# Modulation-head product in the gated layer: high and low weight halves packed into one stationary operand, partial rows summed across ScalarE and VectorE

A Trainium2 kernel in raw Bass, reviewed for correctness before it was run.

## The reference

~~~python
import numpy as np
import jax
import jax.numpy as jnp
def _softmax(x, axis=-1):
    return jax.nn.softmax(x, axis=axis)
def _gelu(x):
    return jax.nn.gelu(x, approximate=True)
def _silu(x):
    return jax.nn.silu(x)
def _sigmoid(x):
    return jax.nn.sigmoid(x)
def _layernorm(x, axis=-1, eps=1e-05):
    m = jnp.mean(x, axis=axis, keepdims=True)
    v = jnp.var(x, axis=axis, keepdims=True)
    return (x - m) / jnp.sqrt(v + eps)
def _scatter_add(tgt, idx, src, axis=0):
    return tgt.at[idx].add(src)
def _segment_sum(src, seg, n):
    return jax.ops.segment_sum(src, seg, n)
kernel_name = 'mk_cond_resid_d4_seqx_r2_a95349'
def setup_inputs(seed: int=0):
    np.random.seed(seed)
    _w = jnp.asarray
    def _rec_inputs():
        import jax
        import jax.numpy as jnp
        _rk = jax.random.key(seed)
        x = 7.22e-05 + 1 * jax.random.normal(jax.random.fold_in(_rk, 1), (2, 2048, 512), jnp.float32)
        _lenS = 2048 - jax.random.randint(jax.random.fold_in(_rk, 7), (2,), 0, max(1, 2048 // 4) + 1, jnp.int32)
        _lenS2 = 2048 - jax.random.randint(jax.random.fold_in(_rk, 8), (2,), 0, max(1, 2048 // 4) + 1, jnp.int32)
        condB_tauraws = -5.74692 + 0.777674 * jax.random.normal(jax.random.fold_in(_rk, 11), (2,), jnp.float32)
        cond_256 = -0.000235209 + 0.019331 * jax.random.normal(jax.random.fold_in(_rk, 12), (2, 128), jnp.float32)
        condB_bn2 = jnp.zeros((2,), jnp.float32)
        cond_1024 = -4.10585e-05 + 0.0199478 * jax.random.normal(jax.random.fold_in(_rk, 14), (2, 512), jnp.float32)
        itok_B_0_30 = jax.random.randint(jax.random.fold_in(_rk, 15), (2,), 0, 31, jnp.int32)
        itok_B_0_8 = jax.random.randint(jax.random.fold_in(_rk, 16), (2,), 0, 9, jnp.int32)
        itok_B_0_7 = jax.random.randint(jax.random.fold_in(_rk, 17), (2,), 0, 8, jnp.int32)
        return (x, condB_tauraws, cond_256, condB_bn2, cond_1024, itok_B_0_30, itok_B_0_8, itok_B_0_7)
    x, condB_tauraws, cond_256, condB_bn2, cond_1024, itok_B_0_30, itok_B_0_8, itok_B_0_7 = _rec_inputs()
    def _L0_cond_setup():
        import jax, jax.numpy as jnp
        import numpy as np
        import math
        B, T, E, D = (4, 1024, 512, 4)
        def _tau_init(t):
            a = 0.1 ** (1.0 / max(t - 1, 1))
            tt = -math.log(max(a, 1e-10))
            return math.log(math.exp(tt) - 1 + 1e-10)
        def causal_ema(b, tau_raw):
            alpha = jnp.exp(-jax.nn.softplus(tau_raw)).astype(b.dtype)
            def step(h, bt):
                h = alpha * h + bt
                return (h, h)
            h0 = jnp.zeros((b.shape[0], b.shape[2]), b.dtype)
            _, hs = jax.lax.scan(step, h0, jnp.swapaxes(b, 0, 1))
            return jnp.swapaxes(hs, 0, 1)
        key = jax.random.key(seed)
        ks = jax.random.split(key, 10)
        s = 0.02
        return {'x': jax.random.normal(ks[0], (B, T, E), jnp.float32), 'tau_ctx': jnp.float32(_tau_init(max(T // 2, 4))), 'tau_raws': jnp.array([_tau_init(max(T // 2 ** i, 2)) for i in range(D)], jnp.float32), 'Wg': jax.random.normal(ks[1], (E, 2 * E), jnp.float32) * s, 'bg': jnp.full((E,), -0.5, jnp.float32), 'Wn1': jax.random.normal(ks[2], (E // 4, E), jnp.float32) * s, 'bn1': jnp.zeros((E // 4,), jnp.float32), 'Wn2': jax.random.normal(ks[3], (D, E // 4), jnp.float32) * s, 'bn2': jnp.zeros((D,), jnp.float32), 'blend': jax.random.normal(ks[4], (D, E), jnp.float32) * s, 'Wsoma': jax.random.normal(ks[5], (E, E), jnp.float32) * s, 'bsoma': jnp.zeros((E,), jnp.float32), 'Wtemp': jax.random.normal(ks[6], (E, E), jnp.float32) * s, 'btemp': jnp.zeros((E,), jnp.float32), 'Wout': jax.random.normal(ks[7], (E, E), jnp.float32) * s, 'gamma': jnp.ones((E,), jnp.float32), 'beta': jnp.zeros((E,), jnp.float32)}
    _L0_cond_all = _L0_cond_setup()
    _L0_cond_in = {k: v for k, v in _L0_cond_all.items() if k in ('tau_ctx', 'Wg', 'bg', 'Wn1', 'bn1', 'Wsoma', 'bsoma', 'Wtemp', 'btemp', 'Wout', 'gamma', 'beta')}
    del _L0_cond_all
    def _L1_cond_setup():
        import jax, jax.numpy as jnp
        import numpy as np
        C, I, O = (32, 512, 512)
        B, T = (64, 256)
        key = jax.random.key(seed)
        kx, kc, kw, kb = jax.random.split(key, 4)
        x = jax.random.normal(kx, (B, T, I), dtype=jnp.float32)
        cat_ids = jax.random.randint(kc, (B,), 0, C)
        W = 0.02 * jax.random.normal(kw, (C, I, O), dtype=jnp.float32)
        b = jnp.zeros((C, O), dtype=jnp.float32)
        return {'x': x, 'cat_ids': cat_ids, 'W': W, 'b': b}
    _L1_cond_all = _L1_cond_setup()
    _L1_cond_in = {k: v for k, v in _L1_cond_all.items() if k in ('W', 'b')}
    del _L1_cond_all
    def _L2_cond_setup():
        import jax, jax.numpy as jnp
        import numpy as np
        LN_EPS = 1e-05
        key = jax.random.key(seed)
        ks = jax.random.split(key, 8)
        B, S, H, A, L = (32, 1024, 512, 128, 10)
        return {'hidden_states': jax.random.normal(ks[0], (B, S, H), dtype=jnp.float32), 'language_ids': jax.random.randint(ks[1], (B,), 0, L, dtype=jnp.int64), 'W1': jax.random.normal(ks[2], (L, H, A), dtype=jnp.float32) * (1.0 / np.sqrt(H)), 'b1': jnp.zeros((L, A), dtype=jnp.float32), 'W2': jax.random.normal(ks[3], (L, A, H), dtype=jnp.float32) * (1.0 / np.sqrt(A)), 'b2': jnp.zeros((L, H), dtype=jnp.float32), 'gamma': jnp.ones((L, H), dtype=jnp.float32), 'beta': jnp.zeros((L, H), dtype=jnp.float32)}
    _L2_cond_all = _L2_cond_setup()
    _L2_cond_in = {k: v for k, v in _L2_cond_all.items() if k in ('W1', 'b1', 'W2', 'b2', 'gamma', 'beta')}
    del _L2_cond_all
    def _L3_cond_setup():
        import jax, jax.numpy as jnp
        import numpy as np
        S, O, H = (8, 512, 512)
        B, N = (32, 256)
        key = jax.random.key(seed)
        k1, k2, k3, k4 = jax.random.split(key, 4)
        x = jax.random.normal(k1, (B, N, H), dtype=jnp.float32)
        subject_id = jax.random.randint(k2, (B,), 0, S)
        wbound = jnp.sqrt(2.0 / 6.0) * jnp.sqrt(3.0 / H)
        weight = jax.random.uniform(k3, (S, O, H), minval=-wbound, maxval=wbound, dtype=jnp.float32)
        bbound = 1.0 / jnp.sqrt(H)
        bias = jax.random.uniform(k4, (S, O), minval=-bbound, maxval=bbound, dtype=jnp.float32)
        return {'x': x, 'subject_id': subject_id, 'weight': weight, 'bias': bias}
    _L3_cond_all = _L3_cond_setup()
    _L3_cond_in = {k: v for k, v in _L3_cond_all.items() if k in ('weight', 'bias')}
    del _L3_cond_all
    return {'x': x, 'condB_tauraws': condB_tauraws, 'cond_256': cond_256, 'condB_bn2': condB_bn2, 'cond_1024': cond_1024, 'itok_B_0_30': itok_B_0_30, 'itok_B_0_8': itok_B_0_8, 'itok_B_0_7': itok_B_0_7, 'L0_cond_tau_ctx': _L0_cond_in['tau_ctx'], 'L0_cond_Wg': _L0_cond_in['Wg'], 'L0_cond_bg': _L0_cond_in['bg'], 'L0_cond_Wn1': _L0_cond_in['Wn1'], 'L0_cond_bn1': _L0_cond_in['bn1'], 'L0_cond_Wsoma': _L0_cond_in['Wsoma'], 'L0_cond_bsoma': _L0_cond_in['bsoma'], 'L0_cond_Wtemp': _L0_cond_in['Wtemp'], 'L0_cond_btemp': _L0_cond_in['btemp'], 'L0_cond_Wout': _L0_cond_in['Wout'], 'L0_cond_gamma': _L0_cond_in['gamma'], 'L0_cond_beta': _L0_cond_in['beta'], 'L1_cond_W': _L1_cond_in['W'], 'L1_cond_b': _L1_cond_in['b'], 'L2_cond_W1': _L2_cond_in['W1'], 'L2_cond_b1': _L2_cond_in['b1'], 'L2_cond_W2': _L2_cond_in['W2'], 'L2_cond_b2': _L2_cond_in['b2'], 'L2_cond_gamma': _L2_cond_in['gamma'], 'L2_cond_beta': _L2_cond_in['beta'], 'L3_cond_weight': _L3_cond_in['weight'], 'L3_cond_bias': _L3_cond_in['bias']}
def reference(x, condB_tauraws, cond_256, condB_bn2, cond_1024, itok_B_0_30, itok_B_0_8, itok_B_0_7, L0_cond_tau_ctx, L0_cond_Wg, L0_cond_bg, L0_cond_Wn1, L0_cond_bn1, L0_cond_Wsoma, L0_cond_bsoma, L0_cond_Wtemp, L0_cond_btemp, L0_cond_Wout, L0_cond_gamma, L0_cond_beta, L1_cond_W, L1_cond_b, L2_cond_W1, L2_cond_b1, L2_cond_W2, L2_cond_b2, L2_cond_gamma, L2_cond_beta, L3_cond_weight, L3_cond_bias):
    import jax
    import jax.numpy as jnp
    def _L0_cond_ref(x, tau_ctx, tau_raws, Wg, bg, Wn1, bn1, Wn2, bn2, blend, Wsoma, bsoma, Wtemp, btemp, Wout, gamma, beta):
        import jax, jax.numpy as jnp
        import numpy as np
        import math
        B, T, E, D = (4, 1024, 512, 4)
        def _tau_init(t):
            a = 0.1 ** (1.0 / max(t - 1, 1))
            tt = -math.log(max(a, 1e-10))
            return math.log(math.exp(tt) - 1 + 1e-10)
        def causal_ema(b, tau_raw):
            alpha = jnp.exp(-jax.nn.softplus(tau_raw)).astype(b.dtype)
            def step(h, bt):
                h = alpha * h + bt
                return (h, h)
            h0 = jnp.zeros((b.shape[0], b.shape[2]), b.dtype)
            _, hs = jax.lax.scan(step, h0, jnp.swapaxes(b, 0, 1))
            return jnp.swapaxes(hs, 0, 1)
        ctx = causal_ema(x, tau_ctx)
        gate_in = jnp.concatenate([x, ctx], axis=-1)
        wg = jax.nn.sigmoid(jnp.einsum('btc,ec->bte', gate_in, Wg) + bg)
        gated = x * wg
        h1 = jax.nn.gelu(jnp.einsum('btc,hc->bth', x, Wn1) + bn1, approximate=False)
        mod = 0.5 + jax.nn.sigmoid(jnp.einsum('bth,dh->btd', h1, Wn2) + bn2)
        traces = jax.vmap(lambda tau, m: causal_ema(gated * m[..., None], tau))(tau_raws, jnp.moveaxis(mod, -1, 0))
        blend_w = jax.nn.softmax(blend, axis=0)
        temporal = jnp.einsum('dbtc,dc->btc', traces, blend_w)
        gate = jax.nn.sigmoid(jnp.einsum('btc,ec->bte', temporal, Wtemp) + btemp)
        soma = jax.nn.gelu(jnp.einsum('btc,ec->bte', x, Wsoma) + bsoma, approximate=False)
        out = jnp.einsum('btc,ec->bte', soma * gate, Wout)
        mu = out.mean(-1, keepdims=True)
        var = out.var(-1, keepdims=True)
        return (out - mu) / jnp.sqrt(var + 1e-05) * gamma + beta
    def _L1_cond_ref(x, cat_ids, W, b):
        import jax, jax.numpy as jnp
        import numpy as np
        C, I, O = (32, 512, 512)
        B, T = (64, 256)
        selected_W = W[cat_ids]
        selected_b = b[cat_ids]
        if x.ndim == 2:
            return jnp.einsum('bi,bio->bo', x, selected_W) + selected_b
        return jnp.einsum('bti,bio->bto', x, selected_W) + selected_b[:, None, :]
    def _L2_cond_ref(hidden_states, language_ids, W1, b1, W2, b2, gamma, beta):
        import jax, jax.numpy as jnp
        import numpy as np
        LN_EPS = 1e-05
        w1 = W1[language_ids]
        w2 = W2[language_ids]
        h = jnp.einsum('bsh,bha->bsa', hidden_states, w1) + b1[language_ids][:, None, :]
        h = jax.nn.relu(h)
        adapted = jnp.einsum('bsa,bah->bsh', h, w2) + b2[language_ids][:, None, :]
        x = hidden_states + adapted
        mean = jnp.mean(x, axis=-1, keepdims=True)
        var = jnp.mean(jnp.square(x - mean), axis=-1, keepdims=True)
        normed = (x - mean) * jax.lax.rsqrt(var + LN_EPS)
        return normed * gamma[language_ids][:, None, :] + beta[language_ids][:, None, :]
    def _L3_cond_ref(x, subject_id, weight, bias):
        import jax, jax.numpy as jnp
        import numpy as np
        S, O, H = (8, 512, 512)
        B, N = (32, 256)
        W = weight[subject_id]
        b = bias[subject_id]
        y = jnp.einsum('bnh,boh->bno', x, W) + b[:, None, :]
        return y
    x = x + _L0_cond_ref(x, L0_cond_tau_ctx, condB_tauraws, L0_cond_Wg, L0_cond_bg, L0_cond_Wn1, L0_cond_bn1, cond_256, condB_bn2, cond_1024, L0_cond_Wsoma, L0_cond_bsoma, L0_cond_Wtemp, L0_cond_btemp, L0_cond_Wout, L0_cond_gamma, L0_cond_beta)
    x = x + _L1_cond_ref(x, itok_B_0_30, L1_cond_W, L1_cond_b)
    x = x + _L2_cond_ref(x, itok_B_0_8, L2_cond_W1, L2_cond_b1, L2_cond_W2, L2_cond_b2, L2_cond_gamma, L2_cond_beta)
    x = x + _L3_cond_ref(x, itok_B_0_7, L3_cond_weight, L3_cond_bias)
    return x
_drawn_inputs = setup_inputs
def setup_inputs(seed=0):
    import zlib
    import numpy as np
    out = dict(_drawn_inputs(seed))
    spreads = {'condB_bn2': (0.0, 2.0),
     'L0_cond_bg': (-0.5, 0.6),
     'L0_cond_bn1': (0.0, 0.8),
     'L0_cond_bsoma': (0.0, 0.1),
     'L0_cond_btemp': (0.0, 0.487),
     'L0_cond_gamma': (1.0, 0.2),
     'L0_cond_beta': (0.0, 0.1),
     'L1_cond_b': (0.0, 0.1),
     'L2_cond_b1': (0.0, 0.521),
     'L2_cond_b2': (0.0, 0.371),
     'L2_cond_gamma': (1.0, 0.2),
     'L2_cond_beta': (0.0, 0.1)}
    factors = {'condB_tauraws': 8.0,
     'cond_256': 8.0,
     'cond_1024': 25.058,
     'L0_cond_Wn1': 8.0,
     'L3_cond_bias': 6.316}
    for name, (base, spread) in spreads.items():
        noise = np.random.default_rng([zlib.crc32(name.encode()), seed]).standard_normal(out[name].shape)
        drawn = base * np.exp(spread * noise) if base else spread * noise
        out[name] = jnp.asarray(drawn.astype(out[name].dtype))
    for name, factor in factors.items():
        out[name] = (out[name] * factor).astype(out[name].dtype)
    return out
~~~

## The kernel before

This version passed the check below.

Parts that the change does not touch are left out, as marked.

~~~python
from contextlib import ExitStack
import concourse.bass as bass
from concourse import mybir
P = 128
BLK = 512
ALU = mybir.AluOpType
ACT = mybir.ActivationFunctionType
F32 = mybir.dt.float32
F32R = mybir.dt.float32r
I32 = mybir.dt.int32
U16 = mybir.dt.uint16
EPS = 1e-5
def after(engine, semaphore, count):
    if not isinstance(count, int) or count > 0:
        engine.wait_ge(semaphore, count)
def residual_chain_kernel(nc: bass.Bass, t: dict, out: bass.AP):
    B, SEQ, E = t["x"].shape
    NC = E // P
    NBLK = B * SEQ // BLK
    PER_SEQ = SEQ // BLK
    TILES = BLK // P
    D = t["condB_tauraws"].shape[0]
    H = t["L0_cond_Wn1"].shape[0]
    A = t["L2_cond_W1"].shape[2]
    LAST = NBLK - 1
    BY_TOKEN = NBLK - 2
# ... lines 27 to 30 left out
    n_scratch = nc.dram_tensor("n_scratch", (NBLK, P, TILES, E), F32, kind="Internal").ap()
    xt_scratch = nc.dram_tensor("xt_scratch", (NBLK, P, NC, BLK), F32, kind="Internal").ap()
    mod_rows = nc.dram_tensor("mod_scratch", (D, BLK), F32, kind="Internal").ap()
    with ExitStack() as ctx:
        def sb(name, shape, dt=F32):
            return ctx.enter_context(nc.sbuf_tensor(name, shape, dt))
        def sem(name):
            return ctx.enter_context(nc.semaphore(name))
# ... lines 39 to 47 left out
        gate = sb("gate", [P, 2, BLK])
        t_h, t_l = sb("t_h", [P, NC, BLK], F32R), sb("t_l", [P, NC, BLK], F32R)
        s_h, s_l = sb("s_h", [P, NC, BLK], F32R), sb("s_l", [P, NC, BLK], F32R)
        stage_a = sb("stage_a", [P, 4, E])
        stage_b = sb("stage_b", [P, 4, E])
        tr1, tr0 = stage_b[:, 0:2, :], stage_b[:, 2:4, :]
        ident = sb("ident", [P, P])
        wg_h, wg_l = sb("wg_h", [P, 2 * NC, E], F32R), sb("wg_l", [P, 2 * NC, E], F32R)
        ws_h, ws_l = sb("ws_h", [P, NC, E], F32R), sb("ws_l", [P, NC, E], F32R)
        wt_h, wt_l = sb("wt_h", [P, NC, E], F32R), sb("wt_l", [P, NC, E], F32R)
        wo_h, wo_l = sb("wo_h", [P, NC, E], F32R), sb("wo_l", [P, NC, E], F32R)
        wn1_h, wn1_l = sb("wn1_h", [P, NC, H], F32R), sb("wn1_l", [P, NC, H], F32R)
        wn2_h, wn2_l = sb("wn2_h", [P, D], F32R), sb("wn2_l", [P, D], F32R)
        vectors = [("bn1", "L0_cond_bn1"), ("bsoma", "L0_cond_bsoma"), ("bg", "L0_cond_bg"), ("btemp", "L0_cond_btemp"),
                   ("gamma", "L0_cond_gamma"), ("beta", "L0_cond_beta"), ("blend", "cond_1024"), ("wn2", "cond_256")]
        sizes = [1, NC, NC, NC, NC, NC, D * NC, D]
        firsts = [sum(sizes[:n]) for n in range(len(sizes))]
        ROWS = sum(sizes)
        col_all = sb("col_all", [P, ROWS])
        cols = {n: col_all[:, a:a + s] for (n, _), a, s in zip(vectors, firsts, sizes)}
        col_bn1, col_wn2 = cols["bn1"], cols["wn2"]
        blend = cols["blend"].rearrange("p (d k) -> p d k", d=D)
        col_bn2 = sb("col_bn2", [P, 1])
        col_two = sb("col_two", [P, 1])
        dblend = sb("dblend", [P, D, NC])
# ... lines 73 to 86 left out
        pt = [ctx.enter_context(nc.psum_tensor(f"pt{i}", [P, 512], F32)) for i in range(2)]
        pc = [ctx.enter_context(nc.psum_tensor(f"pc{i}", [P, 512], F32)) for i in range(2)]
        pm = [ctx.enter_context(nc.psum_tensor(f"pm{i}", [P, 512], F32)) for i in range(4)]
        u_bank = [pt[1], pc[0], pc[1], pt[1]]
        v_bank = [pc[0], pc[1], pt[1], pc[0]]
        s_bank = [pc[1], pt[1], pc[0], pc[1]]
        x_in = [sem(f"x_in{s}") for s in range(2)]
        x_turned, x_spread = sem("x_turned"), sem("x_spread")
        n_turned, n_spread = sem("n_turned"), sem("n_spread")
        wout_turned, wout_spread, wout_woven = sem("wout_turned"), sem("wout_spread"), sem("wout_woven")
        first_in = [sem(f"first_in{s}") for s in range(2)]
        mod_out, mod_in = sem("mod_out"), sem("mod_in")
        xt_out, n_out = sem("xt_out"), sem("n_out")
        small_in, wide_in = sem("small_in"), sem("wide_in")
        weight_in = [sem(f"weight_in{n}") for n in range(6)]
        gate_in = [sem(f"gate_in{q}") for q in range(NC)]
        idx_in = sem("idx_in")
        l1_in = [[sem(f"l1_in{b}{half}") for half in range(2)] for b in range(B)]
        l2_in, l3_in = ([sem(f"{n}{b}") for b in range(B)] for n in ("l2_in", "l3_in"))
        lw_in, b3_in = sem("lw_in"), sem("b3_in")
        yn_in, yx_in = sem("yn_in"), sem("yx_in")
        out_done = [sem(f"out_done{s}") for s in range(2)]
        setup_done, setup_v = sem("setup_done"), sem("setup_v")
        consts_v, consts_a = sem("consts_v"), sem("consts_a")
        rows_turned, rows_copied = sem("rows_turned"), sem("rows_copied")
# ... lines 112 to 186 left out
        W_COUNT = [1, 4, 4, 4, 4, 4]
        W_SCALE = [1.0, 1.0, 1.0, 1.0, 1.0, 0.5]
        W_BEFORE = [sum(W_COUNT[:n]) for n in range(6)]
        W_TURNS_BEFORE = [sum(W_COUNT[m] for m in range(n) if m != 3) for n in range(6)]
        BEHIND_U = [[(WGC, [2, 3])], [(WGX, [0, 1])], [(WGX, [2, 3])], []]
        BEHIND_V = [[(WSOMA, [0, 1])], [(WSOMA, [2, 3])], [(WTEMP, [0, 1])], [(WTEMP, [2, 3])]]
# ... lines 193 to 222 left out
        BY_ACT = [(q, a) for q in (2, 3) for a in range(1, 4)]
# ... lines 224 to 532 left out
        def _(pe):
            def product(acc, pairs, start=True, stop=True):
                n = len(pairs)
                for q, (ah, al, bh, bl) in enumerate(pairs):
# ... lines 537 to 539 left out
                return last
            def turn(acc, sources, stop=True):
                for q, src in enumerate(sources):
                    last = nc.tensor.matmul(acc[:, q * P:(q + 1) * P], src, ident[:, :], is_transpose=True,
# ... lines 544 to 573 left out
            def first_products():
# ... lines 575 to 587 left out
                nc.tensor.matmul(pm[0][:, 0:ROWS], h1[0:ROWS, 0:P], ident[0:ROWS, 0:ROWS],
                                 is_transpose=True).then_inc(rows_turned, 1)
            def first_u(m):
                pe.wait_ge(w_hi, W_BEFORE[WGC] + m + 1)
                pe.wait_ge(w_lo, W_BEFORE[WGC] + m + 1)
                if m < 3:
                    pe.wait_ge(xcopy, m + 2)
                else:
                    pe.wait_ge(ctx_scan, 1)
                product(u_bank[m][:, :], of_x(wg_h, wg_l, NC, out_cols(m))).then_inc(u_mm, 1)
            def h1_product(i):
                pe.wait_ge(xcopy, i * TILES + TILES)
                pe.wait_ge(xlo, i * TILES + TILES)
                after(pe, mod_raw, i)
                pairs = of_x(wn1_h, wn1_l, 0, slice(0, H))
                product(pt[0][:, :], pairs).then_inc(h1_mm, 1)
            def u_chunk(i, m):
                if m == 0:
                    after(pe, soma_g, i * NC - 2)
                if m == 1:
                    after(pe, soma_g, i * NC - 1)
                if m == 2:
                    after(pe, soma_g, i * NC)
                if m == 3:
                    pe.wait_ge(ctx_scan, i * NC + 1)
                product(u_bank[m][:, :], of_x(wg_h, wg_l, NC, out_cols(m))).then_inc(u_mm, 1)
            def mod_product(i):
                pe.wait_ge(h1_hi, i + 1)
                pe.wait_ge(h1_lo, i + 1)
                product(pt[0][0:D, :], [(wn2_h[:, :], wn2_l[:, :], h_h[:, :], h_l[:, :])]).then_inc(mod_mm, 1)
            def v_chunk(i, m):
                if m < 3:
                    pe.wait_ge(ctx_scan, i * NC + (m + 2))
                else:
                    pe.wait_ge(z_sum, i * NC + 1)
                product(v_bank[m][:, :], of_x(wg_h, wg_l, 0, out_cols(m))).then_inc(v_mm, 1)
            def soma_chunk(i, m):
                if m < 3:
                    pe.wait_ge(z_sum, i * NC + (m + 2))
                else:
                    pe.wait_ge(soma_g, i * NC + 1)
                product(s_bank[m][:, :], of_x(ws_h, ws_l, 0, out_cols(m))).then_inc(soma_mm, 1)
            def temp_product(j, chunks):
                for c in chunks:
# ... lines 632 to 643 left out
            def out_product(j, k):
# ... lines 645 to 651 left out
                last.then_inc(wo_mm, 1)
            def step_end(i, first=False):
                for m in range(NC):
                    v_chunk(i, m)
# ... lines 656 to 670 left out
            def spin(n):
                for _ in range(n):
                    nc.tensor.matmul(pm[3][:, 0:P], ident[:, :], ident[:, :], is_transpose=True, start=True, stop=True,
                                     skip_group_check=True)
            pe.wait_ge(setup_done, 1)
            spin(10)
            prepare(WN1, [0])
# ... lines 678 to 897 left out
        def _(act):
            def prepare(n, chunks):
                for k in chunks:
# ... lines 901 to 904 left out
                    else:
                        act.wait_ge(w_turned, W_TURNS_BEFORE[n] + k + 1)
                    nc.scalar.activation(hi, w_bank(n, c), ACT.Identity, scale=W_SCALE[n]).then_inc(w_hi, 1)
            def prepare_behind(lists, m):
                for n, chunks in lists[m]:
                    prepare(n, chunks)
            def weave_x(i, c):
# ... lines 912 to 914 left out
                nc.scalar.activation(words16[:, c, :, :], planes16[:, c, :, :].rearrange("p w q -> p q w"),
                                     ACT.Identity).then_inc(x_woven, 1)
            def weave_n(j, c):
                act.wait_ge(n_spread, j * 64 + 64)
                nc.scalar.activation(n_words16[:, c, :, :], planes16[:, c, :, :].rearrange("p w q -> p q w"),
                                     ACT.Identity).then_inc(n_woven, 1)
            def weave_wout(c):
                act.wait_ge(w_turned, W_TURNS_BEFORE[WTEMP] + 4)
                act.wait_ge(wout_spread, 64)
                nc.scalar.activation(n_words16[:, c, :, :], planes16[:, c, :, :].rearrange("p w q -> p q w"),
                                     ACT.Identity).then_inc(wout_woven, 1)
            def wout_hi(c):
                act.wait_ge(wout_woven, c + 1)
                nc.scalar.activation(wo_h[:, c, :], stage_a[:, c, :], ACT.Identity, scale=W_SCALE[WOUT]).then_inc(w_hi, 1)
            def x_hi_part(i, c):
                act.wait_ge(x_woven, i * NC + (c + 1 - NC))
                if c == 0:
                    act.wait_ge(soma_mm, i * NC)
                nc.scalar.activation(x_h[:, c, :], x_t[:, c, :], ACT.Identity).then_inc(xcopy, 1)
            def first_x(k):
                tok = slice(k * P, (k + 1) * P)
                act.wait_ge(tx_done, k + 1)
                src = x_bank(k)[:, :].rearrange("p (c q) -> p c q", c=NC)
                nc.scalar.activation(x_h[:, :, tok], src, ACT.Identity).then_inc(x_high, 1)
            def hidden(i):
                act.wait_ge(h1_mm, i + 1)
                after(act, h1_lo, i)
                after(act, mod_out, i * 16)
                nc.scalar.activation(h1[:, :], pt[0][:, :], ACT.Gelu, bias=col_bn1[:, 0:1]).then_inc(h1_gelu, 1)
                act.wait_ge(h1_gelu, i + 1)
                after(act, mod_mm, i)
                nc.scalar.activation(h_h[:, :], h1[:, :], ACT.Identity).then_inc(h1_hi, 1)
            def gate_tanh(j, m):
                act.wait_ge(wt_mm, j * NC + (m + 1))
# ... lines 949 to 951 left out
            def gated_soma_hi(j, m):
                after(act, wo_mm, j * TILES)
                act.wait_ge(s_prod, j * NC + (m + 1))
                nc.scalar.activation(s_h[:, m, :], gate[:, m % 2, :], ACT.Identity).then_inc(s_hi, 1)
            def gates(j, between=None):
                gate_tanh(j, 0)
                gate_tanh(j, 1)
                gated_soma_hi(j, 0)
                gate_tanh(j, 2)
                gated_soma_hi(j, 1)
                gate_tanh(j, 3)
                if between:
                    between()
                gated_soma_hi(j, 2)
                gated_soma_hi(j, 3)
            def soma_gelu(i, m):
                act.wait_ge(soma_mm, i * NC + (m + 1))
                after(act, s_prod, i * NC + (m - 3))
                nc.scalar.activation(soma[:, m, :], s_bank[m][:, :], ACT.Gelu,
                                     bias=cols["bsoma"][:, m:m + 1]).then_inc(soma_g, 1)
            def mod_tanh(i):
                act.wait_ge(mod_mm, i + 1)
                nc.scalar.activation(h1[0:D, :], pt[0][0:D, :], ACT.Tanh, bias=col_bn2[0:D, 0:1],
                                     scale=0.5).then_inc(mod_raw, 1)
                act.wait_ge(mod_raw, i + 1)
                nc.scalar.activation(h1[0:D, :], h1[0:D, :], ACT.Identity, bias=col_two[0:D, 0:1]).then_inc(mod_t, 1)
            def mod_to_dram(i):
                act.wait_ge(mod_t, i + 1)
                act.dma_start(mod_rows, h1[0:D, :]).then_inc(mod_out, 16)
            def mod_to_all(i):
                act.wait_ge(mod_out, i * 16 + 16)
                act.dma_start(mod[:, :, :], mod_rows.partition_broadcast(P)).then_inc(mod_in, 16)
            def z_tanh(i, m):
                act.wait_ge(z_sum, i * NC + (m + 1))
                nc.scalar.activation(ctx_t[:, m, :], ctx_t[:, m, :], ACT.Tanh, bias=cols["bg"][:, m:m + 1],
                                     scale=0.5).then_inc(z_t, 1)
            def temporal_hi(i, m):
                after(act, wt_mm, i * NC)
                act.wait_ge(blended, i * NC + (m + 1))
                nc.scalar.activation(t_h[:, m, :], tr0[:, m % 2, :], ACT.Identity).then_inc(temp_hi, 1)
            def normalise1(j, k):
                if k == 0:
# ... lines 994 to 997 left out
            def linear_hi(b, chunks):
                for k in chunks:
                    act.wait_ge(l1_eye, b * NC + k + 1)
                    nc.scalar.activation(l1_w(b)[0][:, k, :], l1_raw[b][:, k, :], ACT.Identity).then_inc(l1_hi, 1)
            def traces_part(i, last=False):
                z_tanh(i, 0)
                z_tanh(i, 1)
# ... lines 1005 to 1019 left out
                soma_gelu(i, 1)
                temporal_hi(i, 2)
                for k in range(TILES):
                    normalise1(i - 1, k)
                soma_gelu(i, 2)
                soma_gelu(i, 3)
                temporal_hi(i, 3)
                if not last:
                    for c in range(NC):
                        x_hi_part(i + 1, c)
            def step(i, last=False):
                gates(i - 1, lambda: hidden(i))
                mod_tanh(i)
                mod_to_dram(i)
                weave_n(i - 2, 0)
                weave_n(i - 2, 1)
                mod_to_all(i)
                weave_n(i - 2, 2)
                weave_n(i - 2, 3)
                traces_part(i, last)
            act.wait_ge(setup_v, 4)
            nc.scalar.activation(stats[:, 0, 0:1], keep[:, 0:1], ACT.Gelu)
            prepare(WN1, [0])
            for k in range(TILES):
                first_x(k)
            prepare(WGC, [0])
            prepare(WGC, [1])
            act.wait_ge(rows_turned, 1)
            nc.scalar.activation(col_all[:, :], pm[0][:, 0:ROWS], ACT.Identity).then_inc(rows_copied, 1)
            act.wait_ge(rows_copied, 1)
            hidden(0)
            act.wait_ge(consts_v, 1)
            nc.scalar.activation(alpha[:, :], taus[:, :], ACT.Tanh, scale=-0.5).then_inc(consts_a, 1)
            nc.scalar.activation(w_blend[:, :, :], dblend[:, :, :], ACT.Tanh, scale=0.5).then_inc(consts_a, 1)
            prepare_behind(BEHIND_U, 0)
            mod_tanh(0)
            mod_to_dram(0)
            prepare_behind(BEHIND_U, 1)
            prepare_behind(BEHIND_U, 2)
            mod_to_all(0)
            for m in range(NC):
                z_tanh(0, m)
                prepare_behind(BEHIND_V, m)
            soma_gelu(0, 0)
            weave_x(1, 0)
            weave_x(1, 1)
            soma_gelu(0, 1)
            temporal_hi(0, 0)
            weave_x(1, 2)
            weave_x(1, 3)
            soma_gelu(0, 2)
            soma_gelu(0, 3)
            temporal_hi(0, 1)
            for c in range(NC):
                x_hi_part(1, c)
            hidden(1)
            temporal_hi(0, 2)
            weave_wout(0)
            weave_wout(1)
            temporal_hi(0, 3)
            weave_wout(2)
            weave_wout(3)
            gates(0, lambda: (mod_tanh(1), mod_to_dram(1)))
            mod_to_all(1)
            for c in range(NC):
                wout_hi(c)
            traces_part(1)
            with act.Fori(2, LAST) as i:
                step(i)
            step(LAST, last=True)
            def adapter_hi(b):
                act.wait_ge(l2_in[b], 32)
                for raw, wh, _ in adapter_parts(b):
                    nc.scalar.activation(wh, raw, ACT.Identity).then_inc(l2_hi, 1)
            def subject_hi(b, k, bank):
                act.wait_ge(l3_turned, b * NC + k + 1)
                nc.scalar.activation(l3_w(b)[0][:, k, :], bank[:, :], ACT.Identity).then_inc(l3_hi, 1)
            def y_hi_part(i, c):
                act.wait_ge(y_sum, i * NC + (c + 1))
                if c == 0:
                    after(act, l1_mm, i * NC)
                nc.scalar.activation(x_h[:, c, :], ctx_t[:, c, :], ACT.Identity,
                                     bias=cols["beta"][:, c:c + 1]).then_inc(y_hi, 1)
            def x2_parts(i, m):
                b = i // PER_SEQ
# ... lines 1105 to 1111 left out
                nc.scalar.activation(x2_of(i)[:, m, :], l1_bank(i, m)[:, :], ACT.Identity,
                                     bias=seq["b1b2"][:, b, m:m + 1]).then_inc(x2_hi, 1)
            def x3_hi_part(j, m):
                if j == LAST - 1:
# ... lines 1116 to 1120 left out
                nc.scalar.activation(x3_parts_of(j)[0][:, m, :], x3_of(j)[:, m, :], ACT.Identity,
                                     **bias).then_inc(x3_hi, 1)
            def scale_n2(j, m):
                b = j // PER_SEQ
# ... lines 1125 to 1129 left out
            def relu_part(i):
                act.wait_ge(w1_mm, i + 1)
                after(act, hid_lo, i)
                nc.scalar.activation(h1[:, :], l1_bank(i, 0)[:, :], ACT.Relu,
                                     bias=seq["lb1"][:, i // PER_SEQ, 0:1]).then_inc(relu_done, 1)
                act.wait_ge(relu_done, i + 1)
                after(act, xx_mm, i * TILES)
                nc.scalar.activation(h_h[:, :], h1[:, :], ACT.Identity).then_inc(hid_hi, 1)
            def normalise(j, k):
                act.wait_ge(ln2_rstd, j + 1)
# ... lines 1140 to 1228 left out
        def _(dve):
            def f32(ap):
                return ap.bitcast(F32)
            def prepare(n, chunks):
                for k in chunks:
# ... lines 1234 to 1236 left out
                    nc.vector.scalar_tensor_tensor(lo, w_bank(n, c), W_SCALE[n], f32(hi), ALU.mult,
                                                   ALU.subtract).then_inc(w_lo, 1)
            def prepare_behind(lists, m):
                for n, chunks in lists[m]:
# ... lines 1241 to 1249 left out
            def x_lo_part(k):
                tok = slice(k * P, (k + 1) * P)
                dve.wait_ge(x_high, k + 1)
                src = x_bank(k)[:, :].rearrange("p (c q) -> p c q", c=NC)
                nc.vector.tensor_tensor(x_l[:, :, tok], src, f32(x_h[:, :, tok]), ALU.subtract).then_inc(xlo, 1)
            def x_all_part(k):
                tok = slice(k * P, (k + 1) * P)
                src = x_bank(k)[:, :].rearrange("p (c q) -> p c q", c=NC)
                nc.vector.tensor_copy(x_t[:, :, tok], src).then_inc(xcopy, 1)
            def x_lo_chunk(i, c):
                dve.wait_ge(xcopy, i * NC + (c + 1))
                nc.vector.tensor_tensor(x_l[:, c, :], x_t[:, c, :], f32(x_h[:, c, :]), ALU.subtract).then_inc(xlo, 1)
            def scan_context(i, c):
                dve.wait_ge(u_mm, i * NC + (c + 1))
                if c == 0:
                    after(dve, ctx_carry, i)
                nc.vector.tensor_tensor_scan(ctx_t[:, c, :], alpha[:, 0:1].to_broadcast([P, BLK]), u_bank[c][:, :],
                                             carry[:, 0, c:c + 1], ALU.mult, ALU.add).then_inc(ctx_scan, 1)
            def hidden_lo(i):
                dve.wait_ge(h1_hi, i + 1)
                after(dve, mod_mm, i)
                nc.vector.tensor_tensor(h_l[:, :], h1[:, :], f32(h_h[:, :]), ALU.subtract).then_inc(h1_lo, 1)
            def gate_soma(j, m):
                dve.wait_ge(gate_t, j * NC + (m + 1))
                dve.wait_ge(soma_g, j * NC + (m + 1))
                nc.vector.scalar_tensor_tensor(gate[:, m % 2, :], gate[:, m % 2, :], 1.0, soma[:, m, :],
                                               ALU.add, ALU.mult).then_inc(s_prod, 1)
            def gated_soma_lo(j, m):
                after(dve, wo_mm, j * TILES)
                dve.wait_ge(s_hi, j * NC + (m + 1))
                nc.vector.tensor_tensor(s_l[:, m, :], gate[:, m % 2, :], f32(s_h[:, m, :]),
                                        ALU.subtract).then_inc(s_lo, 1)
            def gates(j, between=None):
                gate_soma(j, 0)
                gate_soma(j, 1)
# ... lines 1285 to 1292 left out
            def gate_sum(i, m):
# ... lines 1294 to 1296 left out
                dve.wait_ge(v_mm, i * NC + (m + 1))
                nc.vector.tensor_tensor(ctx_t[:, m, :], v_bank[m][:, :], ctx_t[:, m, :], ALU.add).then_inc(z_sum, 1)
            def gate_x(i, m):
                dve.wait_ge(z_t, i * NC + (m + 1))
                nc.vector.scalar_tensor_tensor(ctx_t[:, m, :], ctx_t[:, m, :], 1.0, x_t[:, m, :],
                                               ALU.add, ALU.mult).then_inc(gated, 1)
            def modulate(i, m):
                dve.wait_ge(gated, i * NC + (m + 1))
# ... lines 1305 to 1307 left out
                for d, tr in enumerate((tr0, tr1)):
                    nc.vector.scalar_tensor_tensor(tr[:, m % 2, :], mod[:, d, :], w_blend[:, d, m:m + 1],
                                                   ctx_t[:, m, :], ALU.mult, ALU.mult).then_inc(prods, 1)
            def scan_traces(i, m):
                for d, tr in enumerate((tr0, tr1)):
                    dve.wait_ge(prods, i * (D * NC) + (m * D + d + 1))
                    nc.vector.tensor_tensor_scan(tr[:, m % 2, :], alpha[:, 1 + d:2 + d].to_broadcast([P, BLK]),
                                                 tr[:, m % 2, :], carry[:, D - d, m:m + 1], ALU.mult,
                                                 ALU.add).then_inc(traces, 1)
            def blend_traces(i, m):
                dve.wait_ge(traces, i * (D * NC) + (m + 1) * D)
                dve.wait_ge(tr_carry, i * NC + (m + 1))
                nc.vector.tensor_tensor(tr0[:, m % 2, :], tr0[:, m % 2, :], tr1[:, m % 2, :],
                                        ALU.add).then_inc(blended, 1)
            def temporal_lo(i, m):
                after(dve, wt_mm, i * NC)
                dve.wait_ge(temp_hi, i * NC + (m + 1))
                nc.vector.tensor_tensor(t_l[:, m, :], tr0[:, m % 2, :], f32(t_h[:, m, :]),
                                        ALU.subtract).then_inc(temp_lo, 1)
            def norm_stats(j, k):
                dve.wait_ge(wo_mm, j * TILES + (k + 1))
# ... lines 1329 to 1331 left out
                nc.vector.bn_aggr(mv[:, k, :], stats[:, k, :]).then_inc(ln_mv, 1)
            def y_sum_part(i, c, turned=False):
                if c == 0:
                    dve.wait_ge(yx_in, i * 32 + 32)
# ... lines 1336 to 1340 left out
                nc.vector.scalar_tensor_tensor(ctx_t[:, c, :], n, cols["gamma"][:, c:c + 1],
                                               ctx_t[:, c, :], ALU.mult, ALU.add).then_inc(y_sum, 1)
            def first_linear_lo(chunks):
                for k in chunks:
                    dve.wait_ge(l1_hi, k + 1)
                    wh, wl = l1_w(0)
                    nc.vector.tensor_tensor(wl[:, k, :], l1_raw[0][:, k, :], f32(wh[:, k, :]),
                                            ALU.subtract).then_inc(l1_lo, 1)
            def traces_part(i, last=False, first=False):
                gate_sum(i, 0)
                gate_x(i, 0)
# ... lines 1352 to 1382 left out
                if last:
                    y_sum_part(0, 0)
                    y_sum_part(0, 1)
                blend_traces(i, 3)
                if last:
                    first_linear_lo((0, 1))
                temporal_lo(i, 3)
                if not last:
                    for c in range(NC):
                        x_lo_chunk(i + 1, c)
            def step(i, last=False):
                gates(i - 1, lambda: hidden_lo(i))
                for c in range(NC):
                    scan_context(i, c)
                traces_part(i, last)
            nc.vector.memset(keep[:, :], 1.0).then_inc(setup_v, 1)
            nc.vector.memset(carry[:, :, :], 0.0).then_inc(setup_v, 1)
            nc.vector.memset(col_two[:, :], 2.0).then_inc(setup_v, 1)
            dve.wait_ge(setup_v, 3)
            nc.vector.memset(keep[:, 0:1], 0.0).then_inc(setup_v, 1)
            prepare(WN1, [0])
            x_lo_part(0)
            x_all_part(0)
            x_lo_part(1)
            x_lo_part(2)
            x_lo_part(3)
            prepare(WGC, [0])
            x_all_part(1)
            x_all_part(2)
            prepare(WGC, [1])
            x_all_part(3)
            hidden_lo(0)
            dve.wait_ge(rows_copied, 1)
            dve.wait_ge(wide_in, 16 * 3)
            for d in range(D):
                nc.vector.tensor_tensor(dblend[:, d, :], blend[:, d, :], blend[:, 1 - d, :],
                                        ALU.subtract).then_inc(setup_v, 1)
            nc.vector.tensor_scalar(cols["bg"][:, :], cols["bg"][:, :], 0.5, None, ALU.mult).then_inc(setup_v, 1)
            nc.vector.tensor_scalar(cols["btemp"][:, :], cols["btemp"][:, :], 0.5, None, ALU.mult).then_inc(setup_v, 1)
            nc.vector.tensor_scalar(col_bn2[0:D, :], col_bn2[0:D, :], 0.5, None, ALU.mult).then_inc(consts_v, 1)
            dve.wait_ge(consts_a, 2)
            nc.vector.tensor_scalar(alpha[:, :], alpha[:, :], 0.5, 0.5, ALU.mult, ALU.add).then_inc(setup_v, 1)
            nc.vector.tensor_scalar(w_blend[:, :, :], w_blend[:, :, :], 0.125, 0.125, ALU.mult,
                                    ALU.add).then_inc(setup_v, 1)
            dve.wait_ge(setup_v, 8 + D)
            nc.vector.tensor_scalar(wn2_h[:, :], col_wn2[:, :], 1.0, None, ALU.mult).then_inc(setup_v, 1)
            dve.wait_ge(setup_v, 9 + D)
            nc.vector.tensor_tensor(wn2_l[:, :], col_wn2[:, :], f32(wn2_h[:, :]), ALU.subtract).then_inc(consts_v, 1)
            for c in range(NC):
                scan_context(0, c)
                prepare_behind(BEHIND_U, c)
                if c == 2:
                    turn_soma((0, 1))
            turn_soma((2, 3))
            gate_sum(0, 0)
            prepare_behind(BEHIND_V, 0)
            gate_sum(0, 1)
            gate_x(0, 0)
            prepare_behind(BEHIND_V, 1)
            gate_sum(0, 2)
            gate_x(0, 1)
            modulate(0, 0)
            prepare_behind(BEHIND_V, 2)
# ... lines 1446 to 1457 left out
            for c in range(NC):
                x_lo_chunk(1, c)
            modulate(0, 3)
            scan_traces(0, 2)
            blend_traces(0, 2)
            scan_traces(0, 3)
            temporal_lo(0, 2)
            blend_traces(0, 3)
            hidden_lo(1)
            temporal_lo(0, 3)
            scan_context(1, 0)
            scan_context(1, 1)
            gates(0)
            scan_context(1, 2)
            scan_context(1, 3)
            for c in range(NC):
                dve.wait_ge(w_hi, W_BEFORE[WOUT] + c + 1)
                nc.vector.scalar_tensor_tensor(wo_l[:, c, :], stage_a[:, c, :], W_SCALE[WOUT], f32(wo_h[:, c, :]),
                                               ALU.mult, ALU.subtract).then_inc(w_lo, 1)
            traces_part(1, first=True)
            with dve.Fori(2, LAST) as i:
                step(i)
            step(LAST, last=True)
            def biases():
                dve.wait_ge(lw_in, 16 * 5 * B)
                nc.vector.tensor_tensor(seq["b1b2"][:, :, :], seq["b1"][:, :, :], seq["b2"][:, :, :], ALU.add)
                nc.vector.tensor_tensor(seq["beta_b2"][:, :, :], seq["beta2"][:, :, :], seq["b2"][:, :, :],
                                        ALU.subtract).then_inc(bias_done, 1)
            def subject_lo(b, k, bank):
                dve.wait_ge(l3_hi, b * NC + k + 1)
                wh, wl = l3_w(b)
                nc.vector.tensor_tensor(wl[:, k, :], bank[:, :], f32(wh[:, k, :]),
                                        ALU.subtract).then_inc(l3_lo, 1)
            def y_lo_part(i, c):
                dve.wait_ge(y_hi, i * NC + (c + 1))
                nc.vector.scalar_tensor_tensor(x_l[:, c, :], ctx_t[:, c, :], cols["beta"][:, c:c + 1],
                                               f32(x_h[:, c, :]), ALU.add, ALU.subtract).then_inc(y_lo, 1)
            def x2_lo_part(i, m):
                after(dve, w1_mm, i)
                dve.wait_ge(x2_hi, i * NC + (m + 1))
                c_h, c_l = x2_parts_of(i)
                nc.vector.scalar_tensor_tensor(c_l[:, m, :], l1_bank(i, m)[:, :], seq["b1"][:, i // PER_SEQ, m:m + 1],
                                               f32(c_h[:, m, :]), ALU.add, ALU.subtract).then_inc(x2_lo, 1)
            def x3_sum_part(j, m):
                dve.wait_ge(x2_hi, j * NC + (m + 1))
                if turned_by_pe(j):
                    dve.wait_ge(tn_done, (0 if j == 0 else NC) + (m + 1))
                    after(dve, n2_scaled, 0 if j == 0 else (LAST - 1) * NC)
                    nc.vector.scalar_tensor_tensor(x_planes[:, m, :], n2_bank(j, m)[:, :],
                                                   seq["gamma2"][:, j // PER_SEQ, m:m + 1], x2_of(j)[:, m, :],
                                                   ALU.mult, ALU.add).then_inc(x3_sum, 1)
                else:
                    dve.wait_ge(n2_scaled, (j - 1) * NC + (m + 1))
                    nc.vector.tensor_tensor(stage_b[:, m, :], stage_b[:, m, :], x2_of(j)[:, m, :],
                                            ALU.add).then_inc(x3_sum, 1)
            def x3_lo_part(j, m):
                if j != LAST - 1:
# ... lines 1515 to 1517 left out
                if turned_by_pe(j):
                    nc.vector.scalar_tensor_tensor(c_l[:, m, :], x_planes[:, m, :],
                                                   seq["beta_b2"][:, j // PER_SEQ, m:m + 1],
                                                   f32(c_h[:, m, :]), ALU.add, ALU.subtract).then_inc(x3_lo, 1)
                else:
                    nc.vector.tensor_tensor(c_l[:, m, :], stage_b[:, m, :], f32(c_h[:, m, :]),
                                            ALU.subtract).then_inc(x3_lo, 1)
            def hid_lo_part(i):
                dve.wait_ge(hid_hi, i + 1)
                nc.vector.tensor_tensor(h_l[:, :], h1[:, :], f32(h_h[:, :]), ALU.subtract).then_inc(hid_lo, 1)
            def output(j, k):
                dve.wait_ge(l3_mm, j * TILES + (k + 1))
                if not last_block(j):
                    after(dve, out_done[k % 2], (j * 2 + k // 2) * 16)
                nc.vector.tensor_tensor(out_tile(j, k), l3_bank(j, k)[:, :], mod[:, j // PER_SEQ, :],
                                        ALU.add).then_inc(out_ready, 1)
            def norm2_stats(i, k):
                dve.wait_ge(xx_mm, i * TILES + (k + 1))
# ... lines 1536 to 1539 left out
            def normalise(j, k):
                dve.wait_ge(ln2_rstd, j + 1)
                after(dve, n2_squares, 0 if j == 0 else (LAST - 1) * TILES)
                nc.vector.tensor_scalar(stage_a[:, k, :], pm[k][:, :], rstd[:, k:k + 1], nbias[:, k:k + 1],
                                        ALU.mult, ALU.add).then_inc(n2_dve, 1)
            def turn_squares(j, k):
                dve.wait_ge(n2_act, n2_acts(j - 1) + k + 1)
# ... lines 1547 to 1692 left out
_INS = ['x', 'condB_tauraws', 'cond_256', 'condB_bn2', 'cond_1024', 'itok_B_0_30', 'itok_B_0_8', 'itok_B_0_7',
# ... lines 1694 to 1697 left out
def kernel(**inputs):
# ... lines 1699 to 1704 left out
    for name in _INS:
# ... lines 1706 to 1709 left out
        args[name] = nc.dram_tensor(f"in_{name}_dram", a.shape, _mybir.dt.from_np(a.dtype), kind="ExternalInput").ap()
    x = arrays["in_x_dram"]
    out = nc.dram_tensor("out_0_dram", x.shape, _mybir.dt.from_np(x.dtype), kind="ExternalOutput").ap()
# ... lines 1713 to 1716 left out
~~~

## The change

The small modulation product needed separate passes for the high and low halves of its weights. Both halves now sit in one stationary tile, the high half in columns 0 to D and the low half from column 32, with zeros between, so two matmuls give every term. ScalarE moves the low-half rows from PSUM partitions 32 and up down to partition 0, VectorE adds the high-half rows, and the tanh continues from SBUF. Two new semaphores order the hand-offs, and the bank is released to the next hidden product once the sum has been read.

~~~diff
--- before.py
+++ after.py
@@ -56,9 +56,9 @@
         ws_h, ws_l = sb("ws_h", [P, NC, E], F32R), sb("ws_l", [P, NC, E], F32R)
         wt_h, wt_l = sb("wt_h", [P, NC, E], F32R), sb("wt_l", [P, NC, E], F32R)
         wo_h, wo_l = sb("wo_h", [P, NC, E], F32R), sb("wo_l", [P, NC, E], F32R)
         wn1_h, wn1_l = sb("wn1_h", [P, NC, H], F32R), sb("wn1_l", [P, NC, H], F32R)
-        wn2_h, wn2_l = sb("wn2_h", [P, D], F32R), sb("wn2_l", [P, D], F32R)
+        wn2 = sb("wn2", [P, 32 + D], F32R)
         vectors = [("bn1", "L0_cond_bn1"), ("bsoma", "L0_cond_bsoma"), ("bg", "L0_cond_bg"), ("btemp", "L0_cond_btemp"),
                    ("gamma", "L0_cond_gamma"), ("beta", "L0_cond_beta"), ("blend", "cond_1024"), ("wn2", "cond_256")]
         sizes = [1, NC, NC, NC, NC, NC, D * NC, D]
         firsts = [sum(sizes[:n]) for n in range(len(sizes))]
@@ -95,8 +95,9 @@
         n_turned, n_spread = sem("n_turned"), sem("n_spread")
         wout_turned, wout_spread, wout_woven = sem("wout_turned"), sem("wout_spread"), sem("wout_woven")
         first_in = [sem(f"first_in{s}") for s in range(2)]
         mod_out, mod_in = sem("mod_out"), sem("mod_in")
+        mod_part, mod_sum = sem("mod_part"), sem("mod_sum")
         xt_out, n_out = sem("xt_out"), sem("n_out")
         small_in, wide_in = sem("small_in"), sem("wide_in")
         weight_in = [sem(f"weight_in{n}") for n in range(6)]
         gate_in = [sem(f"gate_in{q}") for q in range(NC)]
@@ -597,9 +598,9 @@
                 product(u_bank[m][:, :], of_x(wg_h, wg_l, NC, out_cols(m))).then_inc(u_mm, 1)
             def h1_product(i):
                 pe.wait_ge(xcopy, i * TILES + TILES)
                 pe.wait_ge(xlo, i * TILES + TILES)
-                after(pe, mod_raw, i)
+                after(pe, mod_sum, i)
                 pairs = of_x(wn1_h, wn1_l, 0, slice(0, H))
                 product(pt[0][:, :], pairs).then_inc(h1_mm, 1)
             def u_chunk(i, m):
                 if m == 0:
@@ -613,9 +614,11 @@
                 product(u_bank[m][:, :], of_x(wg_h, wg_l, NC, out_cols(m))).then_inc(u_mm, 1)
             def mod_product(i):
                 pe.wait_ge(h1_hi, i + 1)
                 pe.wait_ge(h1_lo, i + 1)
-                product(pt[0][0:D, :], [(wn2_h[:, :], wn2_l[:, :], h_h[:, :], h_l[:, :])]).then_inc(mod_mm, 1)
+                rows = pt[0][0:32 + D, :]
+                nc.tensor.matmul(rows, wn2[:, :], h_h[:, :], start=True, stop=False)
+                nc.tensor.matmul(rows, wn2[:, :], h_l[:, :], start=False, stop=True).then_inc(mod_mm, 1)
             def v_chunk(i, m):
                 if m < 3:
                     pe.wait_ge(ctx_scan, i * NC + (m + 2))
                 else:
@@ -968,11 +971,14 @@
                 act.wait_ge(soma_mm, i * NC + (m + 1))
                 after(act, s_prod, i * NC + (m - 3))
                 nc.scalar.activation(soma[:, m, :], s_bank[m][:, :], ACT.Gelu,
                                      bias=cols["bsoma"][:, m:m + 1]).then_inc(soma_g, 1)
+            def mod_low(i):
+                act.wait_ge(mod_mm, i + 1)
+                nc.scalar.activation(h1[0:D, :], pt[0][32:32 + D, :], ACT.Identity).then_inc(mod_part, 1)
             def mod_tanh(i):
-                act.wait_ge(mod_mm, i + 1)
-                nc.scalar.activation(h1[0:D, :], pt[0][0:D, :], ACT.Tanh, bias=col_bn2[0:D, 0:1],
+                act.wait_ge(mod_sum, i + 1)
+                nc.scalar.activation(h1[0:D, :], h1[0:D, :], ACT.Tanh, bias=col_bn2[0:D, 0:1],
                                      scale=0.5).then_inc(mod_raw, 1)
                 act.wait_ge(mod_raw, i + 1)
                 nc.scalar.activation(h1[0:D, :], h1[0:D, :], ACT.Identity, bias=col_two[0:D, 0:1]).then_inc(mod_t, 1)
             def mod_to_dram(i):
@@ -1028,8 +1034,9 @@
                     for c in range(NC):
                         x_hi_part(i + 1, c)
             def step(i, last=False):
                 gates(i - 1, lambda: hidden(i))
+                mod_low(i)
                 mod_tanh(i)
                 mod_to_dram(i)
                 weave_n(i - 2, 0)
                 weave_n(i - 2, 1)
@@ -1051,8 +1058,9 @@
             act.wait_ge(consts_v, 1)
             nc.scalar.activation(alpha[:, :], taus[:, :], ACT.Tanh, scale=-0.5).then_inc(consts_a, 1)
             nc.scalar.activation(w_blend[:, :, :], dblend[:, :, :], ACT.Tanh, scale=0.5).then_inc(consts_a, 1)
             prepare_behind(BEHIND_U, 0)
+            mod_low(0)
             mod_tanh(0)
             mod_to_dram(0)
             prepare_behind(BEHIND_U, 1)
             prepare_behind(BEHIND_U, 2)
@@ -1078,9 +1086,9 @@
             weave_wout(1)
             temporal_hi(0, 3)
             weave_wout(2)
             weave_wout(3)
-            gates(0, lambda: (mod_tanh(1), mod_to_dram(1)))
+            gates(0, lambda: (mod_low(1), mod_tanh(1), mod_to_dram(1)))
             mod_to_all(1)
             for c in range(NC):
                 wout_hi(c)
             traces_part(1)
@@ -1258,8 +1266,11 @@
                 nc.vector.tensor_copy(x_t[:, :, tok], src).then_inc(xcopy, 1)
             def x_lo_chunk(i, c):
                 dve.wait_ge(xcopy, i * NC + (c + 1))
                 nc.vector.tensor_tensor(x_l[:, c, :], x_t[:, c, :], f32(x_h[:, c, :]), ALU.subtract).then_inc(xlo, 1)
+            def mod_add(i):
+                dve.wait_ge(mod_part, i + 1)
+                nc.vector.tensor_tensor(h1[0:D, :], pt[0][0:D, :], h1[0:D, :], ALU.add).then_inc(mod_sum, 1)
             def scan_context(i, c):
                 dve.wait_ge(u_mm, i * NC + (c + 1))
                 if c == 0:
                     after(dve, ctx_carry, i)
@@ -1391,15 +1402,19 @@
                     for c in range(NC):
                         x_lo_chunk(i + 1, c)
             def step(i, last=False):
                 gates(i - 1, lambda: hidden_lo(i))
-                for c in range(NC):
-                    scan_context(i, c)
+                scan_context(i, 0)
+                scan_context(i, 1)
+                mod_add(i)
+                scan_context(i, 2)
+                scan_context(i, 3)
                 traces_part(i, last)
             nc.vector.memset(keep[:, :], 1.0).then_inc(setup_v, 1)
             nc.vector.memset(carry[:, :, :], 0.0).then_inc(setup_v, 1)
             nc.vector.memset(col_two[:, :], 2.0).then_inc(setup_v, 1)
             dve.wait_ge(setup_v, 3)
+            dve.wait_ge(setup_done, 1)
             nc.vector.memset(keep[:, 0:1], 0.0).then_inc(setup_v, 1)
             prepare(WN1, [0])
             x_lo_part(0)
             x_all_part(0)
@@ -1424,13 +1439,16 @@
             nc.vector.tensor_scalar(alpha[:, :], alpha[:, :], 0.5, 0.5, ALU.mult, ALU.add).then_inc(setup_v, 1)
             nc.vector.tensor_scalar(w_blend[:, :, :], w_blend[:, :, :], 0.125, 0.125, ALU.mult,
                                     ALU.add).then_inc(setup_v, 1)
             dve.wait_ge(setup_v, 8 + D)
-            nc.vector.tensor_scalar(wn2_h[:, :], col_wn2[:, :], 1.0, None, ALU.mult).then_inc(setup_v, 1)
-            dve.wait_ge(setup_v, 9 + D)
-            nc.vector.tensor_tensor(wn2_l[:, :], col_wn2[:, :], f32(wn2_h[:, :]), ALU.subtract).then_inc(consts_v, 1)
+            nc.vector.tensor_scalar(wn2[:, 0:D], col_wn2[:, :], 1.0, None, ALU.mult).then_inc(setup_v, 1)
+            nc.vector.tensor_scalar(wn2[:, D:32], ident[:, D:32], 0.0, None, ALU.mult).then_inc(setup_v, 1)
+            dve.wait_ge(setup_v, 10 + D)
+            nc.vector.tensor_tensor(wn2[:, 32:32 + D], col_wn2[:, :], f32(wn2[:, 0:D]), ALU.subtract).then_inc(consts_v, 1)
             for c in range(NC):
                 scan_context(0, c)
+                if c == 1:
+                    mod_add(0)
                 prepare_behind(BEHIND_U, c)
                 if c == 2:
                     turn_soma((0, 1))
             turn_soma((2, 3))
@@ -1466,9 +1484,9 @@
             hidden_lo(1)
             temporal_lo(0, 3)
             scan_context(1, 0)
             scan_context(1, 1)
-            gates(0)
+            gates(0, lambda: mod_add(1))
             scan_context(1, 2)
             scan_context(1, 3)
             for c in range(NC):
                 dve.wait_ge(w_hi, W_BEFORE[WOUT] + c + 1)
~~~

## The check

The check is the build for the chip, then a run in the instruction-level simulator with its race detector on. The run must end, and the outputs must be finite and agree with the reference within bounds. The ways it can end:

A. it passes
B. a data race: two accesses to the same memory (SBUF, PSUM or DRAM) that nothing orders, a PSUM bank conflict among them
C. a semaphore race: a wait that different increments can meet, or an increment or clear that is not ordered with a wait and can change what the wait sees
D. deadlock or hang: instructions wait on each other for ever, whether the build finds the cycle, the simulator stops, or the run times out
E. NaN or inf turns up in an output or on the way
F. wrong values: finite, but they differ from the reference by more than the check allows
G. a read of memory that was never written or still holds another tile's data, or an access out of bounds
H. the build refuses the kernel: no space, an operand or instruction that the hardware rules do not allow, or a check of the builder such as low-precision accumulation
I. the chip stops the program with an error

## The review, before the run

**Arithmetic.** `wn2[:, 0:D]` holds hi, `wn2[:, 32:32 + D]` holds lo, and `wn2[:, D:32]` holds `ident * 0.0`. The matmuls with `h_h` (start) and `h_l` (stop) give rows 0–1 = hi·(h_h+h_l) and rows 32–33 = lo·(h_h+h_l). Their sum is the full product. The 0.5 scale and the bias stay in `mod_tanh`. Every column of the stationary tile is written, so nothing uninitialised is read.

**Operand rules.** The output covers partitions 0–33 of one bank, 512 fp32 wide. `mod_low` reads a slice starting at partition 32 and writes partition 0, both quadrant starts. `mod_add` takes one PSUM input and one SBUF input, both from partition 0. That respects the one-PSUM-input limit in the Trainium skill's "PSUM — Partial Sum Buffer".

**pt[0].** The order is PE `mod_mm`, ACT `mod_low` (`mod_part`), DVE `mod_add` (`mod_sum`), then the next `h1_product` behind `after(pe, mod_sum, i)`. The two readers never overlap, and the next writer follows both. Any omitted wait on `mod_raw` is now stronger, since the tanh waits for `mod_sum`.

**h1.** `mod_low` overwrites rows 0–1 after `mod_mm`. That implies `h1_hi` and `h1_lo`, so both readers of the GELU result have finished. The in-place add waits for `mod_part`, and the tanh waits for `mod_sum`. `hidden(i + 1)` waits for `mod_out`, which lies behind `mod_t`. Safe.

**Counts.** `setup_v` is 4 after the memsets, 6 after `dblend`, 8 after `bg` and `btemp`, and 10 after `alpha` and `w_blend` (`8 + D`). The high half and the zeros make 12, matching `10 + D`. `consts_v` still reaches 2 only after all of `wn2` is complete. `mod_part` and `mod_sum` each rise once per block: block 0, block 1 in `gates(0, ...)`, the loop from 2, and LAST. Each has one incrementing engine.

**Deadlock, block 0.** DVE holds `BEHIND_U[1]` behind `mod_add(0)`. ACT already held that list's `w_hi` behind `mod_tanh(0)`, so PE's path to `mod_mm` could not depend on it. Of the scans, `first_u(3)` needs only the first.

**Deadlock, block 1.** ACT's callback now waits for `mod_sum` before `gated_soma_hi(0, 2)`. DVE's callback must therefore come before `gated_soma_lo(0, 2)`, yet late enough to let ACT reach `gate_tanh(0, 3)`. DVE's `gates` body is mostly omitted. Eight hidden lines fit the ACT order exactly, with the callback after `gate_soma(j, 3)`. Later DVE work, including scans 2 and 3, was already behind `mod_mm(1)` through `s_hi`.

**Deadlock, steps.** `mod_add(i)` stands before scan 2. `u_chunk(i, 3)` needs one scan and `v_chunk(i, 0)` needs two, both available. `v_chunk(i, 1)` needs three, so `mod_product(i)` must precede it on PE. The modulation still has a DRAM round trip before `modulate`, so an early product is the natural order, but the PE loop is not shown. This placement, together with the DVE `gates` body, deserves the least trust.

**Setup wait.** `dve.wait_ge(setup_done, 1)` orders DVE's read of `ident`. It comes before the fourth `setup_v` increment, so it would hang only if the builder of `ident` waited, directly or through another engine, for that increment or for later DVE work. No visible ACT or DVE line increments `setup_done`, and PE needs it at its start, so an independent early setup is likely.

**Space.** `wn2` grows from 16 to 136 bytes per partition, and two semaphores are added. The total SBUF use is not visible, but the increase is small.

**Numerics.** The lo·lo term is now included, so accuracy does not fall. Zero times the finite GELU output stays finite.

Chances: A 83%, B 3%, C 1%, D 6%, E 1%, F 2%, G 1%, H 3%, I 0%.

Forecast: A

## The result

The version passed the check. It also gave the right result on a Trainium2 chip.

## An earlier try

An earlier version of this change deadlocked:

~~~text
DeadlockException: Deadlock detected!
simulate(): machine quiescent with 18 timeline(s) still parked — deadlock:
  core 0 I-1115: parked on SemWait { wait: SyncWait { sync_type: semaphore, id: 151, ant_name: Some("w_hi"), wait_mode: sem_ge_imm, wait_value: Some(9), wait_reg: None }, receive_overhead_ns: 12 }
  core 0 I-3477: parked on SemWait { wait: SyncWait { sync_type: semaphore, id: 114, ant_name: Some("mod_sum"), wait_mode: sem_ge_imm, wait_value: Some(1), wait_reg: None }, receive_overhead_ns: 8 }
  core 0 I-3479: parked on DeviceAcquire { device: Engine { engine: Activation, component: WAIT_STAGE }, role: OTHER, parts: DeviceParts { mask: 65535, mode: 0 } }
  core 0 I-3481: parked on DeviceAcquire { device: Engine { engine: Activation, component: WAIT_STAGE }, role: OTHER, parts: DeviceParts { mask: 65535, mode: 0 } }
  core 0 I-4620: parked on SemWait { wait: SyncWait { sync_type: semaphore, id: 151, ant_name: Some("w_hi"), wait_mode: sem_ge_imm, wait_value: Some(6), wait_reg: None }, receive_overhead_ns: 7 }
  core 0 I-4622: parked on DeviceAcquire { device: Engine { engine: DVE, component: WAIT_STAGE }, role: OTHER, parts: DeviceParts { mask: 65535, mode: 0 } }
[cut]
~~~

From that version to this one:

~~~diff
--- before.py
+++ after.py
@@ -1440,21 +1440,21 @@
             nc.vector.tensor_scalar(w_blend[:, :, :], w_blend[:, :, :], 0.125, 0.125, ALU.mult,
                                     ALU.add).then_inc(setup_v, 1)
             dve.wait_ge(setup_v, 8 + D)
             nc.vector.tensor_scalar(wn2[:, 0:D], col_wn2[:, :], 1.0, None, ALU.mult).then_inc(setup_v, 1)
             nc.vector.tensor_scalar(wn2[:, D:32], ident[:, D:32], 0.0, None, ALU.mult).then_inc(setup_v, 1)
             dve.wait_ge(setup_v, 10 + D)
             nc.vector.tensor_tensor(wn2[:, 32:32 + D], col_wn2[:, :], f32(wn2[:, 0:D]), ALU.subtract).then_inc(consts_v, 1)
             for c in range(NC):
                 scan_context(0, c)
-                prepare_behind(BEHIND_U, c)
                 if c == 1:
                     mod_add(0)
+                prepare_behind(BEHIND_U, c)
                 if c == 2:
                     turn_soma((0, 1))
             turn_soma((2, 3))
             gate_sum(0, 0)
             prepare_behind(BEHIND_V, 0)
             gate_sum(0, 1)
             gate_x(0, 0)
             prepare_behind(BEHIND_V, 1)
             gate_sum(0, 2)
~~~

## Why

The riskiest matter is where `mod_add` stands on VectorE. It is a new link from ScalarE through VectorE and back to ScalarE, and both engines already exchange weight halves through `w_hi`.

**Block 0, decided by the earlier try.** ScalarE's order is `prepare_behind(BEHIND_U, 0)`, `mod_low(0)`, `mod_tanh(0)`, `mod_to_dram(0)`, `prepare_behind(BEHIND_U, 1)`. Before `mod_tanh(0)` it has raised `w_hi` five times: one for `prepare(WN1, [0])`, two for `WGC` chunks 0 and 1, and two for `BEHIND_U[0]`. The sixth increment comes from `BEHIND_U[1]`.

In the earlier try VectorE's order was `scan_context(0, 1)`, `prepare_behind(BEHIND_U, 1)`, `mod_add(0)`. VectorE therefore wanted `w_hi` at 6 first. ScalarE, which holds that increment, stood earlier in its own code, at `act.wait_ge(mod_sum, i + 1)`. The increment it wanted lay behind VectorE's wait.

The log matches this. I-3477 is parked on `mod_sum` 1, with I-3479 and I-3481 queued behind it on Activation. I-4620 is parked on `w_hi` 6, with I-4622 queued on DVE. I-1115, parked on `w_hi` 9, is a bystander that waits for still later increments; its engine is not printed.

The final version puts `mod_add(0)` before `prepare_behind(BEHIND_U, c)` at `c == 1`. VectorE now needs no `w_hi` increment beyond the fifth before it, and ScalarE makes all five before its wait. The rest of the diff between the two versions is the same code, so this order alone separates hang from pass.

**Block 1.** ScalarE's callback in `gates(0, ...)` waits for `mod_sum` 2 before `gated_soma_hi(0, 2)`. `gated_soma_lo(0, 2)` waits for `s_hi` 3, which comes from that line. A `mod_add(1)` placed after `gates(0)` would close the same kind of cycle, provided VectorE's `gates` issues that low part (its body is partly left out; not run). Passing it as the callback avoids this.

**Steps.** `mod_add(i)` stands before `scan_context(i, 2)`. `v_chunk(i, 1)` waits for the third scan, so `mod_product(i)` must precede it on TensorE. That order is left out, but the run ended.

**Bank and rows.** `pt[0]` passes from `mod_mm` to `mod_low`, through `mod_part` to `mod_add`, and through `after(pe, mod_sum, i)` to the next `h1_product`. The old `mod_raw` wait would also have ordered these accesses (not run), because the tanh now follows `mod_sum`; the new wait only frees the bank sooner. In `h1`, rows 0 to 1 are overwritten after `mod_mm`, which implies both readers of the GELU result are done.

**Values.** Rows 0–1 give hi·(h_h + h_l) and rows 32–33 give lo·(h_h + h_l). The counts hold: `setup_v` is 12 at `10 + D`. Without the zeros in `wn2[:, D:32]` the matmul would read never-written columns, which the simulator fills with NaN (not run).

**Not settled.** `dve.wait_ge(setup_done, 1)` may be redundant. VectorE's read of `ident` already follows `rows_copied`, and the transpose behind that semaphore runs on TensorE, which itself waits for `setup_done` at its start. Whether the wait also protects something in the omitted lines cannot be seen. No run without the wait is shown. Whether the change saves time is not shown either.

## On a chip

A simulator pass alone leaves open how silicon treats a 34-partition output: the Trainium skill's "PSUM — Partial Sum Buffer" says written bits go by 32-partition quadrant and column and persist between kernels. The matmul with `start=True` deals with this in the code, and the reported Trainium2 run gave the right result, which says nothing about other timings or other inputs.

## The review in hindsight

The forecast of a pass was right. The deciding step was the one on block 0: "DVE holds `BEHIND_U[1]` behind `mod_add(0)`. ACT already held that list's `w_hi` behind `mod_tanh(0)`". That is precisely the order whose reversal hung in the earlier try, and the review read it from both engines' program order. It could have gone further by counting: five `w_hi` increments precede `mod_tanh(0)`, and the next VectorE preparation wants the sixth.

The block 1 step also asked the right question, placing VectorE's callback late enough for ScalarE to reach `gate_tanh(0, 3)` and before `gated_soma_lo(0, 2)`; the run bears out that no cycle exists there.

The setup step was right that `dve.wait_ge(setup_done, 1)` orders the read of `ident`, and right to weigh whether that wait could hang. It could have added that the visible chain through `rows_turned` and `rows_copied` appears to order that read as well.

## What to carry to other kernels

When one step of an in-order engine is split so that a second engine does the middle, write both engines' programs side by side. Check that nothing ahead of the middle step on the second engine waits, directly or through a third engine, for something the first issues after its new wait. Count the shared semaphore up to that wait: here five increments were available and the misplaced order wanted the sixth. Repeat this for the prologue, each peeled block and the loop, since each may order the neighbouring work differently.
